# Ordering on the Scalar engine between the half-0 attention products and the second half's query feature writes into `rq`

A Trainium2 kernel in raw Bass, reviewed for correctness before it was run.

## The reference

~~~python
import numpy as np
import jax
import jax.numpy as jnp
def _softmax(x, axis=-1):
    return jax.nn.softmax(x, axis=axis)
def _gelu(x):
    return jax.nn.gelu(x, approximate=True)
def _silu(x):
    return jax.nn.silu(x)
def _sigmoid(x):
    return jax.nn.sigmoid(x)
def _layernorm(x, axis=-1, eps=1e-05):
    m = jnp.mean(x, axis=axis, keepdims=True)
    v = jnp.var(x, axis=axis, keepdims=True)
    return (x - m) / jnp.sqrt(v + eps)
def _scatter_add(tgt, idx, src, axis=0):
    return tgt.at[idx].add(src)
def _segment_sum(src, seg, n):
    return jax.ops.segment_sum(src, seg, n)
kernel_name = 'mk_prb_d1_jaxref_r4_6372e9'
def setup_inputs(seed: int=0):
    np.random.seed(seed)
    _w = jnp.asarray
    def _L0_attn_setup():
        import jax, jax.numpy as jnp
        import numpy as np
        EMBED_DIM = 256
        NUM_HEADS = 16
        HEAD_DIM = EMBED_DIM // NUM_HEADS
        NUM_FEATS = 64
        YAT_EPS = 0.1
        BATCH = 4
        SEQ = 1024
        def _spherical_features(x, projection):
            x_norm = x / (jnp.linalg.norm(x, axis=-1, keepdims=True) + 1e-08)
            proj = jnp.einsum('bhsd,hfd->bhsf', x_norm, projection)
            return jax.nn.relu(proj) + YAT_EPS
        key = jax.random.key(seed)
        ks = jax.random.split(key, 6)
        s = 1.0 / np.sqrt(EMBED_DIM)
        return {'x': jax.random.normal(ks[0], (BATCH, SEQ, EMBED_DIM), jnp.float32), 'Wq': jax.random.normal(ks[1], (EMBED_DIM, EMBED_DIM), jnp.float32) * s, 'bq': jnp.zeros((EMBED_DIM,), jnp.float32), 'Wk': jax.random.normal(ks[2], (EMBED_DIM, EMBED_DIM), jnp.float32) * s, 'bk': jnp.zeros((EMBED_DIM,), jnp.float32), 'Wv': jax.random.normal(ks[3], (EMBED_DIM, EMBED_DIM), jnp.float32) * s, 'bv': jnp.zeros((EMBED_DIM,), jnp.float32), 'Wo': jax.random.normal(ks[4], (EMBED_DIM, EMBED_DIM), jnp.float32) * s, 'bo': jnp.zeros((EMBED_DIM,), jnp.float32), 'projection': jax.random.normal(ks[5], (NUM_HEADS, NUM_FEATS, HEAD_DIM), jnp.float32)}
    _L0_attn_in = _L0_attn_setup()
    def _L0_ffn_setup():
        import jax, jax.numpy as jnp
        import numpy as np
        NUM_EXPERTS = 8
        TOP_K = 2
        CAP_RATIO = 1.25
        INIT_STD = 0.02
        key = jax.random.key(seed)
        k1, k2, k3, k4 = jax.random.split(key, 4)
        B, T, H, F = (4, 512, 256, 1024)
        x = jax.random.normal(k1, (B, T, H), jnp.float32)
        router_w = jax.random.normal(k2, (NUM_EXPERTS, H), jnp.float32) * INIT_STD
        w1 = jax.random.normal(k3, (NUM_EXPERTS, H, F), jnp.float32) * INIT_STD
        w2 = jax.random.normal(k4, (NUM_EXPERTS, F, H), jnp.float32) * INIT_STD
        return {'x': x, 'router_w': router_w, 'w1': w1, 'w2': w2}
    _L0_ffn_in = _L0_ffn_setup()
    _d = {'L0_attn_x': _L0_attn_in['x'], 'L0_attn_Wq': _L0_attn_in['Wq'], 'L0_attn_bq': _L0_attn_in['bq'], 'L0_attn_Wk': _L0_attn_in['Wk'], 'L0_attn_bk': _L0_attn_in['bk'], 'L0_attn_Wv': _L0_attn_in['Wv'], 'L0_attn_bv': _L0_attn_in['bv'], 'L0_attn_Wo': _L0_attn_in['Wo'], 'L0_attn_bo': _L0_attn_in['bo'], 'L0_attn_projection': _L0_attn_in['projection'], 'L0_ffn_router_w': _L0_ffn_in['router_w'], 'L0_ffn_w1': _L0_ffn_in['w1'], 'L0_ffn_w2': _L0_ffn_in['w2']}
    _x0 = _d['L0_attn_x']
    _d['L0_attn_x'] = jax.random.normal(jax.random.fold_in(jax.random.key(seed), 1), (8, 1024, 256), dtype=_x0.dtype)
    del _x0
    return _d
def reference(L0_attn_x, L0_attn_Wq, L0_attn_bq, L0_attn_Wk, L0_attn_bk, L0_attn_Wv, L0_attn_bv, L0_attn_Wo, L0_attn_bo, L0_attn_projection, L0_ffn_router_w, L0_ffn_w1, L0_ffn_w2):
    def _L0_attn_ref(x, Wq, bq, Wk, bk, Wv, bv, Wo, bo, projection):
        import jax, jax.numpy as jnp
        import numpy as np
        EMBED_DIM = 256
        NUM_HEADS = 16
        HEAD_DIM = EMBED_DIM // NUM_HEADS
        NUM_FEATS = 64
        YAT_EPS = 0.1
        BATCH = 4
        SEQ = 1024
        def _spherical_features(x, projection):
            x_norm = x / (jnp.linalg.norm(x, axis=-1, keepdims=True) + 1e-08)
            proj = jnp.einsum('bhsd,hfd->bhsf', x_norm, projection)
            return jax.nn.relu(proj) + YAT_EPS
        b, s, _ = x.shape
        def heads(t):
            return jnp.transpose(t.reshape(b, s, NUM_HEADS, HEAD_DIM), (0, 2, 1, 3))
        Q = heads(x @ Wq + bq)
        K = heads(x @ Wk + bk)
        V = heads(x @ Wv + bv)
        Qp = _spherical_features(Q, projection)
        Kp = _spherical_features(K, projection)
        KV = jnp.einsum('bhsf,bhsd->bhfd', Kp, V)
        QKV = jnp.einsum('bhsf,bhfd->bhsd', Qp, KV)
        K_sum = jnp.sum(Kp, axis=2)
        normalizer = jnp.einsum('bhsf,bhf->bhs', Qp, K_sum)[..., None]
        normalizer = jnp.maximum(normalizer, 1e-06)
        out = QKV / normalizer
        out = jnp.transpose(out, (0, 2, 1, 3)).reshape(b, s, EMBED_DIM)
        return out @ Wo + bo
    def _L0_ffn_ref(x, router_w, w1, w2):
        import jax, jax.numpy as jnp
        import numpy as np
        NUM_EXPERTS = 8
        TOP_K = 2
        CAP_RATIO = 1.25
        INIT_STD = 0.02
        B, T, H = x.shape
        E, K = (NUM_EXPERTS, TOP_K)
        xf = x.reshape(-1, H)
        N = xf.shape[0]
        P = N * K
        capacity = int(CAP_RATio * N * K / E) + 1 if False else int(CAP_RATIO * N * K / E) + 1
        logits = xf @ router_w.T
        probs = jax.nn.softmax(logits, axis=-1)
        k_probs, k_idx = jax.lax.top_k(probs, K)
        k_probs = k_probs / jnp.sum(k_probs, axis=-1, keepdims=True)
        flat_e = k_idx.reshape(-1)
        onehot = jax.nn.one_hot(flat_e, E, dtype=jnp.int32)
        rank = jnp.take_along_axis(jnp.cumsum(onehot, axis=0) - 1, flat_e[:, None], axis=1)[:, 0]
        keep = rank < capacity
        slot = jnp.minimum(rank, capacity - 1)
        token_id = jnp.arange(P) // K
        dispatched = jnp.where(keep[:, None], xf[token_id], 0.0)
        buf = jnp.zeros((E, capacity, H), x.dtype).at[flat_e, slot].add(dispatched)
        h = jax.nn.silu(jnp.einsum('ech,ehf->ecf', buf, w1))
        out_buf = jnp.einsum('ecf,efh->ech', h, w2)
        pair_out = out_buf[flat_e, slot] * keep[:, None].astype(x.dtype)
        combined = jnp.sum(pair_out.reshape(N, K, H) * k_probs[..., None], axis=1)
        return combined.reshape(B, T, H) + x
    x = L0_attn_x
    xn = _layernorm(x, axis=-1)
    x = x + _L0_attn_ref(xn, L0_attn_Wq, L0_attn_bq, L0_attn_Wk, L0_attn_bk, L0_attn_Wv, L0_attn_bv, L0_attn_Wo, L0_attn_bo, L0_attn_projection) + _L0_ffn_ref(xn, L0_ffn_router_w, L0_ffn_w1, L0_ffn_w2)
    return x
_drawn_inputs = setup_inputs
def setup_inputs(seed=0):
    import zlib
    import numpy as np
    out = dict(_drawn_inputs(seed))
    spreads = {'L0_attn_bq': (0.0, 0.8),
     'L0_attn_bk': (0.0, 0.8),
     'L0_attn_bv': (0.0, 0.1),
     'L0_attn_bo': (0.0, 0.1)}
    factors = {'L0_attn_Wq': 5.889, 'L0_attn_Wk': 5.289, 'L0_attn_Wv': 2.89, 'L0_attn_projection': 8.0}
    for name, (base, spread) in spreads.items():
        noise = np.random.default_rng([zlib.crc32(name.encode()), seed]).standard_normal(out[name].shape)
        drawn = base * np.exp(spread * noise) if base else spread * noise
        out[name] = jnp.asarray(drawn.astype(out[name].dtype))
    for name, factor in factors.items():
        out[name] = (out[name] * factor).astype(out[name].dtype)
    return out
~~~

## The kernel before

This version failed with a data race:

~~~text
RaceCondition: Single-core race (core 0)
WRITE(area) without proper synchronization with prior op READ(area) which is PE instruction #609, but this WRITE is only synchronized with PE instructions through #600.
Prior Instruction I-3842 :  PE Matmult out=[dt.float32@bank1_set:[[512, 128], [1, 34]]] in=[dt.float16@area_set+68080:[[92992, 128], [1, 34]], dt.float16@area_set+58400:[[92992, 128], [1, 128]]] start_tensor_calc=False stop_tensor_calc=False tile_size=(128, 128) tile_position=(0, 0) 
Current Instruction I-782 : ACT Activation wait:S[feat_filled]>=25 out=[dt.float16@area_set+58016:[[92992, 128], [1, 512]]] in=[dt.float32@bank2_set:[[512, 128], [1, 512]], 0, 1, 0] func=ActivationFunctionType.Relu  update:S[feat_relu]++1
~~~

Parts that the change does not touch are left out, as marked.

~~~python
from contextlib import ExitStack
import concourse.bass as bass
from concourse import mybir
P = 128
B, S, D = 8, 1024, 256
H, HD, F = 16, 16, 64
E, TOPK, FF = 8, 2, 1024
N = B * S
CAP = int(1.25 * N * TOPK / E) + 1
NT = S // P
HT = NT // 2
HS = HT * P
KC = D // P
PAIRS = H // 2
KVW = 2 * (HD + 1)
WCOLS = 3 * D + E
TS = 256
MT = (N * TOPK + E * (TS - 1)) // TS
RROWS = -(-CAP // TS) * TS
TRASH = E * RROWS
DUMP = TRASH + TS
META_ROWS = DUMP + N * TOPK
GRP = 8
XR = 4
HALVES = 5
XT = 4
NG = -(-MT // GRP)
LASTG = MT - (NG - 1) * GRP
assert LASTG >= 5 and NG > 2
W_SCALE = 16.0
R_SCALE = 256.0
H_SCALE = 64.0
P_SCALE = 1.0 / 16.0
EPSF = 0.1 * P_SCALE
MAGIC = 1597463007.0
F32, F16, I32, U32 = mybir.dt.float32, mybir.dt.float16, mybir.dt.int32, mybir.dt.uint32
ALU = mybir.AluOpType
ACT = mybir.ActivationFunctionType
AX = mybir.AxisListType
PASSES = ((0, 0), (0, 1), (1, 0))
LANES = ((0, 1), (2, 3))
# ... lines 42 to 45 left out
BODY = (attn("rank", "vsum", "kvT") + prep("xT0", "xT1") + attn("cn", "ab0", "ab1", "ab2", "ab3") + prep("xT2", "xT3")
        + attn("ab4", "ab5", "ab6", "ab7") + prep("v0", "v1", "nrm0", "v2", "nrmT0", "v3") + attn("oT0", "oT1", "out0", "out1")
        + attn("oT2", "oT3") + prep("v4", "v5") + attn("out2", "out3") + prep("v6", "nrm1", "v7", "nrmT1"))
PREP = [u for u in BODY if u[0] == "prep"]
TAIL = [u for u in BODY if u[0] == "attn"]
PER = {"prep": len(PREP), "attn": len(TAIL)}
NTH = {use: n + 1 for part in (PREP, TAIL) for n, use in enumerate(part)}
RANK_AT = {"body": 3, "tail": 1}
SMALL_BANKS = 3
BIG_BANKS = 4
ACT_READS = {"xT0", "xT1", "xT2", "xT3", "oT0", "oT1", "oT2", "oT3", "nrm0", "nrm1", "vsum", "cn"} | {f"v{t}" for t in range(NT)}
QK_USES, FEAT_USES, QF_USES = 2 * 4, 2 * NT + 2 * PAIRS, 2 * PAIRS
# ... lines 58 to 62 left out
SEQ = ([(u[0], u[1], 0) for u in PREP]
       + [(u[0], u[1], b + (u[0] == "prep")) for b in range(B - 1) for u in BODY]
       + [(u[0], u[1], B - 1) for u in TAIL])
SLOT = {use: n for n, use in enumerate(SEQ)}
# ... lines 67 to 84 left out
def moe_attention(nc, x, Wq, bq, Wk, bk, Wv, bv, Wo, bo, proj_t, router_t, w1, w2, out):
    xrows = x.rearrange("b s d -> (b s) d")
    orows = out.rearrange("b s d -> (b s) d")
    xs = nc.dram_tensor("xn_split", [N + P, 2 * D], F16, kind="Internal").ap()
    meta = nc.dram_tensor("slot_table", [META_ROWS, 2], I32, kind="Internal").ap()
    wsplit = nc.dram_tensor("experts_split", [E, P, 4, 2, 1024], F16, kind="Internal").ap()
    with ExitStack() as ctx:
        def sb(name, shape, dt):
            return ctx.enter_context(nc.sbuf_tensor(name, shape, dt))
        def sem(name):
            return ctx.enter_context(nc.semaphore(name))
        bank = [ctx.enter_context(nc.psum_tensor(f"bank{i}", [P, 512], F32)) for i in range(8)]
# ... lines 97 to 120 left out
        AREA = 16384 + 166528 + 3072
        EXPERT = 4 * 2 * 1024
# ... lines 123 to 232 left out
        xs_stored = [sem(f"xs_stored{i}") for i in range(2)]
        prep_filled, attn_filled = sem("prep_filled"), sem("attn_filled")
        prep_read, attn_read = sem("prep_read"), sem("attn_read")
        prep_taken, attn_taken = sem("prep_taken"), sem("attn_taken")
        filled = {"prep": prep_filled, "attn": attn_filled}
        read = {("prep", "dve"): prep_read, ("attn", "dve"): attn_read, ("prep", "act"): prep_taken, ("attn", "act"): attn_taken}
        qk_filled = sem("qk_filled")
# ... lines 240 to 274 left out
        def small_ap(phase, part, name, b, eng=None):
# ... lines 276 to 279 left out
            return small[i]
        def nth(part, name, b):
            return b * PER[part] + NTH[(part, name)]
        def wait_read(eng, part, name, b, wait=None):
# ... lines 284 to 297 left out
                src = w1_rows[bass.ds(e * D + c * P, P), :]
                dst = w_raw[c % 2]
            else:
                src = w2_rows[bass.ds(e * FF + (c - 2) * 4 * P, 4 * P), :].rearrange("(c p) d -> p c d", p=P)
                dst = w_raw[c % 2].rearrange("p (c d) -> p c d", c=4)
            if c >= 2:
                hold(sp, w_lo, e * 4 + c - 1)
            sp.dma_start(dst, src).then_inc(w_in[c % 2], 16)
        def w_store(sp, e, c):
            dst = ws_rows[bass.ds(e * P, P), c, :]
            hold(sp, w_lo, e * 4 + c + 1)
            sp.dma_start(dst, w_st[c % 2].rearrange("p h n -> p (h n)")).then_inc(w_out[c % 2], 16)
        def x_load(sp, b, half):
            src = xrows[b * S + half * HS:b * S + half * HS + HS, :].rearrange("(t p) d -> p t d", p=P)
            n = 2 * b + half - HALVES
            if n >= 0:
                wait_read(sp, "attn", f"out{2 * (n % 2) + 1}", n // 2)
            if b > 0:
                sp.wait_ge(x_loaded[half], b * 16)
            sp.dma_start(x_in(b, half), src).then_inc(x_loaded[half], 16)
        def xs_store(sp, b, half):
            dst = xs[bass.ds(b * S + half * HS, HS), :].rearrange("(t p) n -> p t n", p=P)
            hold(sp, xl_split, b * 2 + half + 1)
            sp.dma_start(dst, xhl[half].rearrange("p t h n -> p t (h n)")).then_inc(xs_stored[half], 16)
        def out_store(sp, b, k):
            dst = orows[bass.ds(b * S + k * 2 * P, 2 * P), :].rearrange("(t p) d -> p t d", p=P)
            wait_read(sp, "attn", f"out{k}", b, hold)
            sp.dma_start(dst, osb[k % 2]).then_inc(out_stored[k % 2], 16)
        def sp_turn(sp, b, phase, x_next=True):
            body = phase == "body"
            if body and x_next:
                x_load(sp, b + 2, 0)
            if body:
                xs_store(sp, b + 1, 0)
            w_store(sp, b, 0)
            w_load(sp, b, 2)
            if body:
                xs_store(sp, b + 1, 1)
            w_store(sp, b, 1)
            w_load(sp, b, 3)
            w_store(sp, b, 2)
            if body:
                w_load(sp, b + 1, 0)
            out_store(sp, b, 0)
            out_store(sp, b, 1)
            if body and x_next:
                x_load(sp, b + 2, 1)
            out_store(sp, b, 2)
            out_store(sp, b, 3)
            w_store(sp, b, 3)
            if body:
                w_load(sp, b + 1, 1)
        def rows_turn(sp, t):
            sp.wait_ge(rows_in[t % XR], (t // XR + 1) * 32)
            if t >= XT:
                sp.wait_ge(mh_filled, (t - XT) * 4 + 4)
            for a in range(2):
                sp.dma_start_transpose(moe_xT[t % XT][:, :, a * P:(a + 1) * P], xg[:, t % XR, a, :]).then_inc(rows_turned[t % XT], 16)
        @block.sync
        def _(sp):
            for half in range(2):
                x_load(sp, 0, half)
            for n, w in enumerate((Wq, Wk, Wv)):
                sp.dma_start(raw_w[:, :, n * D:(n + 1) * D], w.rearrange("(k p) n -> p k n", p=P)).then_inc(weights_loaded, 16)
            sp.dma_start(raw_w[:, :, 3 * D:], router_t.rearrange("(k p) n -> p k n", p=P)).then_inc(weights_loaded, 16)
            sp.dma_start(raw_o, Wo.rearrange("(k p) n -> p k n", p=P)).then_inc(weights_loaded, 16)
            sp.dma_start(bv_col[:, :], bv.rearrange("(k p) -> p k", p=P), allow_slow_non_contiguous=True).then_inc(weights_loaded, 16)
            sp.dma_start(bo_row, bo.rearrange("(a n) -> a n", a=1)).then_inc(weights_loaded, 16)
            for n, v_ in enumerate((bq, bk)):
                sp.dma_start(bqk[:, n, :], v_.rearrange("(k p) -> p k", p=P),
                             allow_slow_non_contiguous=True).then_inc(weights_loaded, 16)
            sp.wait_ge(proj_zeroed, 1)
            per_head = proj_t.rearrange("(m l) d f -> l d m f", m=KC)
            for l in range(H // KC):
                sp.dma_start(raw_p[l * HD:(l + 1) * HD, :, l * F:(l + 1) * F], per_head[l]).then_inc(proj_loaded, 16)
            sp.wait_ge(slots_cleared, 1)
            sp.dma_start(meta[0:DUMP, :].rearrange("(p a) c -> p (a c)", p=P), clear[:, 0:2 * DUMP // P]).then_inc(table_cleared, 16)
            sp.dma_start(xs[N:N + P, :], zero_rows).then_inc(zero_stored, 16)
            sp.wait_ge(consts_ready, 1)
            for half in range(2):
                x_load(sp, 1, half)
                xs_store(sp, 0, half)
                w_load(sp, 0, half)
            sp.wait_ge(bias_split, 1)
            for hl in range(2):
                for side in range(2):
                    sp.dma_start(bo_two[hl:hl + 1, side * D:(side + 1) * D], bo_hl[0:1, hl, :]).then_inc(bias_placed, 16)
            sp_turn(sp, 0, "body")
            for b in range(1, B - 2):
                sp_turn(sp, b, "body")
            sp_turn(sp, B - 2, "body", x_next=False)
            for n in range(2):
                sp.wait_ge(w_out[n], 16 * 2 * (E - 1))
            for e in range(E):
                if e == 1:
                    sp_turn(sp, B - 1, "tail")
                    for n in range(2):
                        sp.wait_ge(w_out[n], 16 * 2 * E)
                    wait_read(sp, "attn", "out3", B - 1)
                    for n in range(2):
                        sp.wait_ge(out_stored[n], 16 * 2 * B)
                    sp.wait_ge(meta_stored, 16 * TOPK * NT * B)
                    sp.wait_ge(tab_ready, 1)
                if e > 0:
                    sp.wait_ge(experts_in, 16 * e)
                sp.dma_start(we[:, e * EXPERT:(e + 1) * EXPERT],
                             wsplit[e].rearrange("p c h n -> p (c h n)")).then_inc(experts_in, 16)
                if e > 0:
                    rows_turn(sp, e - 1)
            sp.wait_ge(experts_in, 16 * E)
            for t in range(E - 1, MT):
                rows_turn(sp, t)
        def w_high(act, e, c, first=False):
            hold(act, w_in[c % 2], (e * 2 + c // 2 + 1) * 16)
            if not (first and c < 2):
                hold(act, w_out[c % 2], (e * 2 + c // 2) * 16)
            nc.scalar.activation(w_raw[c % 2], w_raw[c % 2], ACT.Copy, scale=R_SCALE).then_inc(w_scaled, 1)
            hold(act, w_scaled, e * 4 + c + 1)
            nc.scalar.activation(w_st[c % 2][:, 0, :], w_raw[c % 2], ACT.Copy).then_inc(w_hi, 1)
        def qk_read_half(act, b, half, n0=0, n1=4):
            for n in range(n0, n1):
                side, m = n // 2, n % 2
                act.wait_ge(qk_filled, b * QK_USES + half * 4 + n + 1)
                nc.scalar.activation(sq[:, side, m, :], big[n][:, :], ACT.Square,
                                     bias=bqk_w[:, side, m:m + 1]).then_inc(qk_squared, 1)
                nc.scalar.activation((q_hl, k_hl)[side][half][:, m, 0, :], big[n][:, :], ACT.Identity,
                                     bias=bqk_w[:, side, m:m + 1]).then_inc(qk_high, 1)
        def k_relu(act, b, g):
            for j in range(4):
                n = g * 4 + j
                act.wait_ge(feat_filled, b * FEAT_USES + n + 1)
                if j == 0 and g >= 2:
                    act.wait_ge(kv_tile_done, b * NT + 2 * (g - 1))
                nc.scalar.activation(rk[g % 2][:, :, :, j * P:(j + 1) * P],
                                     big[j][:, :].rearrange("p (t m f) -> p t m f", t=2, m=KC), ACT.Relu).then_inc(feat_relu, 1)
        def q_relu(act, b, half):
            for p_ in range(PAIRS):
                n = 2 * NT + half * PAIRS + p_
                act.wait_ge(feat_filled, b * FEAT_USES + n + 1)
                nc.scalar.activation(rq[:, p_, 0, :], big[n % BIG_BANKS][:, :], ACT.Relu).then_inc(feat_relu, 1)
        def take(act, phase, part, name, b):
            act.wait_ge(filled[part], nth(part, name, b))
            return small_ap(phase, part, name, b)
        def xn_high(act, b, half, first=False):
            if not first:
                hold(act, xs_stored[half], b * 16)
            act.wait_ge(xn_ready, b * 2 + half + 1)
            nc.scalar.copy(xhl[half][:, :, 0, :], xn).then_inc(xn_split, 1)
        def xT_copy(act, phase, b, half):
            for j in range(2):
                src = f16(take(act, phase, "prep", f"xT{2 * half + j}", b)).rearrange("p (t c q) -> p c t q", t=2, c=4)
                dst = xT[half].rearrange("p c (t q) -> p c t q", q=P)[:, :, 2 * j:2 * j + 2, :]
                nc.scalar.copy(dst, src).then_inc(prep_taken, 1)
        def v_copy(act, phase, b, t):
            nc.scalar.copy(v32[:, t, :], take(act, phase, "prep", f"v{t}", b)[:, 0:D + E]).then_inc(prep_taken, 1)
        def squares_copy(act, phase, b, half):
            nc.scalar.copy(nT, take(act, phase, "prep", f"nrm{half}", b)[:, :]).then_inc(prep_taken, 1)
        def resid_rows(act, b, half):
            act.wait_ge(resid_scales, b * 2 + 2)
            x_rows = x_in(b, half)
            for t in range(HT):
                n = half * HT + t
                ins = nc.scalar.activation(x_rows[:, t, :], x_rows[:, t, :], ACT.Identity, bias=shift[:, n:n + 1],
                                           scale=grow[:, n:n + 1])
            ins.then_inc(resid_ready, 1)
        def last_copies(act, phase, b):
            v_copy(act, phase, b, HT + 2)
            squares_copy(act, phase, b, 1)
            v_copy(act, phase, b, HT + 3)
        def o_hi(act, b, half):
            act.wait_ge(o_ready, b * 2 + half + 1)
            nc.scalar.copy(o_hl.rearrange("p t l (h d) -> p l t h d", h=H)[:, 0], nd[half][:, :, :, 0:HD]).then_inc(o_high, 1)
        def oT_copy(act, phase, b, half):
            for j in range(2):
                src = f16(take(act, phase, "attn", f"oT{2 * half + j}", b)).rearrange("p (t c q) -> p t c q", t=2, c=4)
                nc.scalar.copy(oT[:, 2 * j:2 * j + 2], src).then_inc(attn_taken, 1)
        def act_turn(act, b, phase, first=False):
            body = phase == "body"
            k_relu(act, b, 0)
            w_high(act, b, 0, first)
            k_relu(act, b, 1)
            act.wait_ge(gate_in, b + 1)
            nc.scalar.activation(eg, dl, ACT.Exp, scale=1.0 / R_SCALE).then_inc(gate_exp, 1)
            k_relu(act, b, 2)
            w_high(act, b, 1, first)
            k_relu(act, b, 3)
            if body:
                xn_high(act, b + 1, 0)
            nc.scalar.copy(cs_b.rearrange("p h d -> p (h d)"), take(act, phase, "attn", "vsum", b)[:, 0:H * (HD + 1)]) \
                .then_inc(attn_taken, 1)
            q_relu(act, b, 0)
            if body:
                xT_copy(act, phase, b + 1, 0)
            nc.scalar.copy(cn_b.rearrange("p h d -> p (h d)"), take(act, phase, "attn", "cn", b)[:, 0:H * (HD + 1)]) \
                .then_inc(attn_taken, 1)
            if body:
                xn_high(act, b + 1, 1)
            w_high(act, b, 2)
            if not body:
                w_high(act, b, 3)
            q_relu(act, b, 1)
            if body:
                xT_copy(act, phase, b + 1, 1)
                qk_read_half(act, b + 1, 0, 0, 2)
            o_hi(act, b, 0)
            if body:
                qk_read_half(act, b + 1, 0, 2, 4)
                v_copy(act, phase, b + 1, 0)
                v_copy(act, phase, b + 1, 1)
                squares_copy(act, phase, b + 1, 0)
                v_copy(act, phase, b + 1, 2)
                v_copy(act, phase, b + 1, 3)
            oT_copy(act, phase, b, 0)
            o_hi(act, b, 1)
            if body:
                resid_rows(act, b + 1, 0)
                qk_read_half(act, b + 1, 1, 0, 4)
                w_high(act, b, 3)
                resid_rows(act, b + 1, 1)
            oT_copy(act, phase, b, 1)
            if body:
                v_copy(act, phase, b + 1, HT)
                v_copy(act, phase, b + 1, HT + 1)
                last_copies(act, phase, b + 1)
        def silu(act, t, u, first):
            for j in range(4):
                act.wait_ge(mh_filled, t * 4 + j + 1)
                if not first:
                    act.wait_ge(mh_split, t * 4 + j - 3)
                nc.scalar.activation(h32[j].rearrange("p a b -> p (a b)"), big[j][:, :], ACT.Silu,
                                     scale=1.0 / R_SCALE).then_inc(mh_silu, 1)
        def y_scale(act, t, u, first):
            act.wait_ge(my_filled, t + 1)
            if not first:
                act.wait_ge(added, (t - 1) * 32)
            yb = bank[6 + u % 2]
            for a in range(2):
                nc.scalar.activation(y_sb[u % 2][:, a, :], yb[:, a * D:(a + 1) * D], ACT.Copy,
                                     scale=mt[:, u % GRP, a, 1:2].bitcast(F32)).then_inc(my_read, 1)
        @block.scalar
        def _(act):
            for half in range(2):
                xn_high(act, 0, half, first=True)
                if half == 0:
                    xT_copy(act, "first", 0, 0)
            act.wait_ge(w_ready, 1)
            qk_read_half(act, 0, 0, 0, 2)
            xT_copy(act, "first", 0, 1)
            qk_read_half(act, 0, 0, 2, 4)
            v_copy(act, "first", 0, 0)
            v_copy(act, "first", 0, 1)
            squares_copy(act, "first", 0, 0)
            v_copy(act, "first", 0, 2)
            v_copy(act, "first", 0, 3)
            qk_read_half(act, 0, 1)
            v_copy(act, "first", 0, HT)
            v_copy(act, "first", 0, HT + 1)
            last_copies(act, "first", 0)
            for half in range(2):
                resid_rows(act, 0, half)
            act_turn(act, 0, "body", first=True)
            for b in range(1, B - 1):
                act_turn(act, b, "body")
            act_turn(act, B - 1, "tail")
            wait_read(act, "attn", "out3", B - 1)
            for n in range(2):
                act.wait_ge(out_stored[n], 16 * 2 * B)
                act.wait_ge(w_out[n], 16 * 2 * E)
            def group(g, first=False, last=False):
                for u in range(LASTG if last else GRP):
                    silu(act, g * GRP + u, u, first and u == 0)
                    if not (first and u == 0):
                        y_scale(act, g * GRP + u - 1, u - 1 + GRP, first and u <= 2)
            group(0, first=True)
            for g in range(1, NG - 1):
                group(g)
            group(NG - 1, last=True)
            y_scale(act, MT - 1, LASTG - 1, False)
        def qk_project(pe, b, half, first):
            for n in range(4):
                t = half * 4 + n
                side, m = n // 2, n % 2
                if half == 1:
                    pe.wait_ge(qk_split, b * QK_USES + n + 1)
                elif not first:
                    pe.wait_ge(qf_split, (b - 1) * QF_USES + 12 + n + 1)
                if n == 0:
                    wait_read(pe, "prep", f"xT{2 * half + 1}", b)
                for i, (wl, xl) in enumerate(PASSES):
                    for k in range(KC):
                        c0 = side * D + m * P
                        mm = nc.tensor.matmul(big[n][:, :], w_hl[:, wl, k, c0:c0 + P], xT[half][:, xl * KC + k, :],
                                              start=(i == 0 and k == 0), stop=(i == 2 and k == KC - 1))
                mm.then_inc(qk_filled, 1)
        def x_transpose(pe, phase, b, half):
            pe.wait_ge(xl_split, b * 2 + half + 1)
            for j in range(2):
                dst = f16(small_ap(phase, "prep", f"xT{2 * half + j}", b, pe)).rearrange("p (t c q) -> p t c q", t=2, c=4)
                if j == 0:
                    pe.wait_ge(xn_split, b * 2 + half + 1)
                for tl in range(2):
                    for hl in range(2):
                        for k in range(KC):
                            mm = nc.tensor.transpose(dst[:, tl, hl * KC + k, :],
                                                     xhl[half][:, 2 * j + tl, hl, k * P:(k + 1) * P], ident16[:, :])
                mm.then_inc(prep_filled, 1)
        def v_project(pe, phase, b, t):
            half, tl = t // HT, t % HT
            dst = small_ap(phase, "prep", f"v{t}", b, pe)
            for i, (xl, wl) in enumerate(PASSES):
                for k in range(KC):
                    mm = nc.tensor.matmul(dst[:, 0:D + E], xT[half][:, xl * KC + k, tl * P:(tl + 1) * P],
                                          w_hl[:, wl, k, 2 * D:], start=(i == 0 and k == 0), stop=(i == 2 and k == KC - 1))
            mm.then_inc(prep_filled, 1)
        def square_sums(pe, phase, b, half):
            dst = small_ap(phase, "prep", f"nrm{half}", b, pe)
            pe.wait_ge(qk_squared, b * QK_USES + half * 4 + 4)
            for g in range(4):
                mm = nc.tensor.matmul(dst[32 * g:32 * g + 32, :], hsel[:, :], sq[:, g // 2, g % 2, :], start=True, stop=True)
            mm.then_inc(prep_filled, 1)
        def square_turn(pe, phase, b, half):
            dst = small_ap(phase, "prep", f"nrmT{half}", b, pe)
            wait_read(pe, "prep", f"nrm{half}", b)
            for t in range(HT):
                mm = nc.tensor.transpose(dst[:, t * P:(t + 1) * P], nT[:, t * P:(t + 1) * P], ident32[:, :])
            mm.then_inc(prep_filled, 1)
        def k_features(pe, b, g):
            if g % 2 == 0:
                pe.wait_ge(qk_split, b * QK_USES + g // 2 * 4 + 4)
            for lanes in LANES:
                for j in lanes:
                    n = g * 4 + j
                    if g == 0:
                        pe.wait_ge(qk_split, b * QK_USES + 4 + n + 1)
                    else:
                        pe.wait_ge(feat_relu, b * FEAT_USES + n - BIG_BANKS + 1)
                for tl in range(2):
                    tok = ((2 * g + tl) % HT) * P
                    for m in range(KC):
                        c = (tl * KC + m) * P
                        for i, (kl, pl) in enumerate(PASSES):
                            for j in lanes:
                                rows_ = slice(32 * j, 32 * j + 32)
                                mm = nc.tensor.matmul(big[j][:, c:c + P], k_hl[g // 2][rows_, m, kl, tok:tok + P],
                                                      p_hl[rows_, pl, m, j * P:(j + 1) * P], start=(i == 0), stop=(i == 2))
                                if tl == 1 and m == KC - 1 and i == 2:
                                    mm.then_inc(feat_filled, 1)
        def bias_project(pe):
            for i, (bl, wl) in enumerate(PASSES):
                for m in range(KC):
                    mm = nc.tensor.matmul(kvbank[0:1, 0:D], bv_hl[:, bl, m:m + 1], wo_hl[:, wl, m, :],
                                          start=(i == 0 and m == 0), stop=(i == 2 and m == KC - 1))
            mm.then_inc(bias_through, 1)
        def kv_sum(pe, b, t):
            if b == 0 and t == 0:
                pe.wait_ge(bias_split, 1)
            pe.wait_ge(feat_relu, b * FEAT_USES + t // 2 * 4 + 4)
            if t % HT == 0:
                pe.wait_ge(vp_ready, b * 2 + t // HT + 1)
            for m in range(KC):
                for s in range(2):
                    for j in range(4):
                        h = 8 * m + 2 * j + s
                        c = 2 * m + s
                        mm = nc.tensor.matmul(kvbank[32 * j:32 * j + 32, c * F:(c + 1) * F], vp[:, t, h, :],
                                              rk[t // 2 % 2][:, t % 2, m, (2 * j + s) * F:(2 * j + s + 1) * F],
                                              start=(t == 0 and c == 0), stop=(t == NT - 1), skip_group_check=True)
            mm.then_inc(kv_tile_done, 1)
        def q_features(pe, b, half, m):
            for lanes in LANES:
                for j in lanes:
                    n = 2 * NT + half * PAIRS + m * 4 + j
                    if half == 0 and m == 0:
                        pe.wait_ge(feat_relu, b * FEAT_USES + n - BIG_BANKS + 1)
                    else:
                        pe.wait_ge(qf_split, b * QF_USES + n - 2 * NT - BIG_BANKS + 1)
                for i, (pl, ql) in enumerate(PASSES):
                    for j in lanes:
                        rows_ = slice(32 * j, 32 * j + 32)
                        mm = nc.tensor.matmul(big[j][:, :], p_hl[rows_, pl, m, j * P:(j + 1) * P],
                                              q_hl[half][rows_, m, ql, :], start=(i == 0), stop=(i == 2))
                        if i == 2:
                            mm.then_inc(feat_filled, 1)
        def attend(pe, phase, b, t):
            half, tl = t // HT, t % HT
            dst = small_ap(phase, "attn", f"ab{t}", b, pe)
            if tl == 0:
                pe.wait_ge(qf_split, b * QF_USES + (half + 1) * PAIRS)
                pe.wait_ge(kv_split, b + 1)
            for p_ in range(PAIRS):
                for i, (rl, kl) in enumerate(PASSES):
                    mm = nc.tensor.matmul(dst[:, p_ * KVW:(p_ + 1) * KVW], rq[:, p_, rl, tl * P:(tl + 1) * P],
                                          kv_hl[:, kl, p_, :], start=(i == 0), stop=(i == 2))
            mm.then_inc(attn_filled, 1)
        def o_transpose(pe, phase, b, half):
            for j in range(2):
                dst = f16(small_ap(phase, "attn", f"oT{2 * half + j}", b, pe)).rearrange("p (t c q) -> p t c q", t=2, c=4)
                if j == 0:
                    pe.wait_ge(o_split, b * 2 + half + 1)
                for tl in range(2):
                    for hl in range(2):
                        for m in range(KC):
                            mm = nc.tensor.transpose(dst[:, tl, hl * KC + m, :],
                                                     o_hl[:, 2 * j + tl, hl, m * P:(m + 1) * P], ident16[:, :])
                mm.then_inc(attn_filled, 1)
        def o_project(pe, phase, b, half):
            for j in range(2):
# ... lines 705 to 709 left out
                for tl in range(2):
                    for i, (ol, wl) in enumerate(PASSES):
                        for m in range(KC):
                            mm = nc.tensor.matmul(dst[:, tl * D:(tl + 1) * D], oT[:, 2 * j + tl, ol * KC + m, :],
                                                  wo_hl[:, wl, m, :], start=False,
                                              stop=(tl == 1 and i == 2 and m == KC - 1))
                mm.then_inc(attn_filled, 1)
        def count_ranks(pe, phase, b):
            dst = small_ap(phase, "attn", "rank", b, pe)
# ... lines 719 to 721 left out
            for s in range(1, NT + 1):
                mm = nc.tensor.matmul(dst[:, s * E:(NT + 1) * E], ones16[:, :], m16f[:, 0:(NT + 1 - s) * E],
                                      start=False, stop=(s == NT), skip_group_check=True)
            mm.then_inc(attn_filled, 1)
        def pe_turn(pe, b, phase):
            body = phase == "body"
# ... lines 728 to 737 left out
            nc.tensor.matmul(dst[:, 0:H * (HD + 1)], cfeat[:, :], vsum.rearrange("p h d -> p (h d)"),
                             start=True, stop=True).then_inc(attn_filled, 1)
            kv_sum(pe, b, NT - 1)
            q_features(pe, b, 0, 0)
            dst = small_ap(phase, "attn", "kvT", b, pe)
            pe.wait_ge(kvt_copied, b + 1)
            for m in range(KC):
                mm = nc.tensor.transpose(dst[:, m * P:(m + 1) * P], kvt[:, m * P:(m + 1) * P], ident32[:, :])
            mm.then_inc(attn_filled, 1)
            q_features(pe, b, 0, 1)
            if body:
# ... lines 749 to 751 left out
            nc.tensor.matmul(dst[:, 0:PAIRS * KVW], cfeat[:, :], kvf.rearrange("p a c -> p (a c)"),
                             start=True, stop=True).then_inc(attn_filled, 1)
            for t in range(HT - 1):
                attend(pe, phase, b, t)
# ... lines 756 to 1034 left out
        def drain(dve, phase, part, name, b):
            dve.wait_ge(filled[part], nth(part, name, b))
            return small_ap(phase, part, name, b)
        def qk_halves(dve, b, half, n0=0, n1=4):
# ... lines 1039 to 1138 left out
        def attend_drain(dve, phase, b, t):
            src = drain(dve, phase, "attn", f"ab{t}", b)[:, 0:H * (HD + 1)].rearrange("p (h d) -> p h d", h=H)
            v.tensor_tensor(nd[t // HT][:, t % HT], src, nd[t // HT][:, t % HT], ALU.add).then_inc(attn_read, 1)
        def normalise(dve, b, half):
            wait_read(dve, "attn", f"ab{half * 4 + 3}", b)
            nq = norm[:, half, :, 0:2, :].rearrange("p t g e -> p t (g e)")
            cha.link(v.scalar_tensor_tensor(dn, nq, 1e-6 * P_SCALE * P_SCALE, nd[half][:, :, :, HD], ALU.mult, ALU.max))
# ... lines 1146 to 1212 left out
        def tile_table(dve):
            K = RROWS // TS
# ... lines 1215 to 1326 left out
def kernel(**inputs):
# ... lines 1328 to 1340 left out
    for name, value in layout.items():
        a = _np.ascontiguousarray(value)
        arrays[f"in_{name}_dram"] = a
        args.append(nc.dram_tensor(f"in_{name}_dram", a.shape, _mybir.dt.from_np(a.dtype), kind="ExternalInput").ap())
    args.append(nc.dram_tensor("out_0_dram", (B, S, D), _mybir.dt.float32, kind="ExternalOutput").ap())
# ... lines 1346 to 1349 left out
~~~

## The change

`rq` holds the query features of one half of the sequence. The Tensor engine reads them in `attend`, and the Scalar engine refills the buffer for the second half in `q_relu(act, b, 1)`. The last product of half 0 may be issued after the first feature group of half 1, so `feat_filled` alone does not show that `rq` is free. The change makes the Scalar engine wait on `attn_filled` for `ab3` of the same batch before it refills the buffer.

~~~diff
--- before.py
+++ after.py
@@ -494,8 +494,9 @@
                 xn_high(act, b + 1, 1)
             w_high(act, b, 2)
             if not body:
                 w_high(act, b, 3)
+            act.wait_ge(attn_filled, nth("attn", f"ab{HT - 1}", b))
             q_relu(act, b, 1)
             if body:
                 xT_copy(act, phase, b + 1, 1)
                 qk_read_half(act, b + 1, 0, 0, 2)
~~~

## The check

The check is the build for the chip, then a run in the instruction-level simulator with its race detector on. The run must end, and the outputs must be finite and agree with the reference within bounds. The ways it can end:

A. it passes
B. a data race: two accesses to the same memory (SBUF, PSUM or DRAM) that nothing orders, a PSUM bank conflict among them
C. a semaphore race: a wait that different increments can meet, or an increment or clear that is not ordered with a wait and can change what the wait sees
D. deadlock or hang: instructions wait on each other for ever, whether the build finds the cycle, the simulator stops, or the run times out
E. NaN or inf turns up in an output or on the way
F. wrong values: finite, but they differ from the reference by more than the check allows
G. a read of memory that was never written or still holds another tile's data, or an access out of bounds
H. the build refuses the kernel: no space, an operand or instruction that the hardware rules do not allow, or a check of the builder such as low-precision accumulation
I. the chip stops the program with an error

## The review, before the run

**The reported race.** The write starts at 58016 and covers 512 fp16 elements, which is `rq[:, 0, 0, :]`. The read starts at 58400, which is 384 further on, so `tl = 3`. With `start` and `stop` both false it is the second pass of pair 0 in `attend(3)`.

The wait `feat_filled >= 25` is met by `n = 24`, the first bank of `q_features(pe, b, 1, 0)`. After that increment the group issues one more matmul for lane 1 and six for lanes 2 and 3. Then `attend(3)` pass 0 is eight instructions on, and pass 1 is nine. 600 + 9 = 609, so `attend(3)` directly follows `q_features(1, 0)`. No second feature group lies between them, although those lines are not shown.

**Does the new wait close it?** `nth("attn", "ab3", b)` is `b * PER["attn"] + 8`. The attn uses run rank, vsum, kvT, cn, ab0, ab1, ab2, ab3, and the visible Tensor order fits this. `attend` puts its increment on its last matmul (`mm.then_inc(attn_filled, 1)`), after every pair and both `rl` planes. All eight writes of `q_relu(act, b, 1)` come after the wait on the in-order Scalar queue. The count only grows and only the Tensor engine raises it, so no other increment can meet the wait early.

**Low plane of `rq`.** The residual for half 1 needs the new high plane, so its writer must follow `feat_relu`. That increment now follows the `ab3` wait, so the order carries over. The writer is in lines not shown.

**Half 0 of the next batch.** `q_relu(b+1, 0)` waits for features that the Tensor engine issues after `ab7` of batch `b`. No added wait is needed there.

**Deadlock, the main new risk.** `ab3` must not depend on Scalar work after the wait.
- `q_features(1, 0)` needs `qf_split` at 5 to 8 within the batch. These are half-0 splits, fed by `q_relu(act, b, 0)`, which is earlier in the Scalar stream.
- `q_features(1, 1)` needs 9 to 12, which do depend on the delayed Relus. By the instruction count it comes after `ab3`.
- With three small banks in body order, ab0, ab1 and ab2 reuse the banks of xT0, xT1 and cn. All three are copied by the Scalar engine before the new wait. `ab3` reuses `ab0`, drained by the Vector engine.
- The Vector engine must therefore drain `ab0` before blocking on half-1 features. Its order is hidden, but the tool message helps: it names the `ab3` read as prior to the Relu, so at batch 0 `ab3` ran without that Relu.
- Later body batches use the same code. In the tail the predecessors are vsum, kvT, cn and ab0, again nothing later on the Scalar engine. The tail Vector order is the least visible point.

**Weight staging.** `w_high(act, b, 2)`, and in the tail `w_high(act, b, 3)`, stay ahead of the wait. The Sync engine's stores and loads see the same order as before.

**Big banks.** `q_features(1, 0)` still waits on `qf_split` before overwriting `big[j]`. The Relus only start later, and nothing rewrites `big[j]` until `qf_split` moves.

**Other Scalar buffers checked.**
- `rk` reuse waits on `kv_tile_done` at 2 and 4, matching tiles 0–1 and 2–3.
- `sq`, `nT`, `o_hl` and `oT` are rewritten only after a later filled count that the Tensor engine raises past their readers.

**Build and numerics.** `nth`, `attn_filled` and `HT` are in scope, and `"ab3"` is a valid key. Two waits before one activation already occur in `k_relu` and `xn_high`. No arithmetic, shape or dtype changes.

**Least trusted place.** The hidden Vector order around `attend_drain` and the half-1 split, in the tail above all. A second fault masked by the first race is also possible, since the previous run stopped in batch 0.

Chances: A 83%, B 7%, C 1%, D 5%, E 0.5%, F 2%, G 0.5%, H 0.5%, I 0.5%.

Forecast: A.

## The result

The version passed the check. It also gave the right result on a Trainium2 chip.

## Why

**The buffer `rq`.** The Scalar engine writes its high plane with `nc.scalar.activation(rq[:, p_, 0, :], ...)`. The Tensor engine reads both planes in `attend` through `rq[:, p_, rl, tl * P:(tl + 1) * P]`. One buffer serves both halves, so half 1 must not be written until `attend(3)`, the last product of half 0, has read it.

The earlier run shows that `feat_filled` did not give this order. Its message has a Relu that waits for 25, which is `n = 24`, the first bank of half 1. That ties the write only to PE instruction 600. After it come one matmul of lanes 0 and 1 and six of lanes 2 and 3, up to 607. Then 608 and 609 are passes 0 and 1 of the first pair in the next block. The address fits: 58400 − 58016 = 384 = 3 × 128, token tile 3. So the late reader is `attend(3)`, issued after `q_features` of half 1, `m = 0`.

**The new wait.** `act.wait_ge(attn_filled, nth("attn", f"ab{HT - 1}", b))` asks for `b * 20 + 8`, where `HT` is 4. The attn uses of a batch run rank, vsum, kvT, cn, ab0 to ab3, so `ab3` is the eighth. `attend` puts `mm.then_inc(attn_filled, 1)` on its last matmul, after all eight pairs and three passes. The Trainium skill, "PSUM — Partial Sum Buffer", states that an update attached to an engine instruction fires when that instruction completes. The wait stands before all eight Relus of `q_relu(act, b, 1)` on one in-order queue. The diff has no other line, so the two runs together decide that this wait removes the reported race.

**No cycle.** In Scalar order, `q_relu(act, b, 0)`, the `cn` copy and, in the body, the copies of xT0 and xT1 all come before the wait. In Tensor order, `attend(3)` comes after `q_features(1, 0)`. That block needs `qf_split` only up to 8 within the batch, which is half 0. So, as far as the printed waits show, `ab3` needs nothing that the Scalar engine does after the wait. The earlier message also names an `ab3` read as prior to the first half-1 Relu, which agrees with this. The passing run covers all eight batches, the tail included.

**Next batch.** `q_relu(act, b + 1, 0)` has no such wait. Its features are issued in the next `pe_turn`, after `ab7` on the same Tensor queue, so `feat_filled` is enough there.

**Slips that would break it (not run).**
- With `ab{HT - 2}` the wait would ask for `b * 20 + 7`, which is reached before `q_features(1, 0)`. The same race would remain.
- With `ab{HT}` the Scalar engine would wait for `attend(4)` before the half-1 Relus. In Tensor order `attend(4)` first waits for `qf_split` at `b * 16 + 16`, which counts half-1 splits. If those splits follow the Relus, as their role suggests, neither side could move.
- With the wait placed after `q_relu(act, b, 1)`, the writes would again be unordered.

**Not settled.** The writer of the low plane of `rq`, the Vector engine's order around `attend_drain`, and the choice of small bank are in lines left out. The pass shows that they work, not by which lines. No run shows what the wait costs in time.

## On a chip

A simulator pass leaves open whether the chip's real timing and leftover PSUM state give the same values; here one run on a Trainium2 chip gave the right result. That PSUM data and `has_written` bits persist from earlier kernels rests on the Trainium skill, "PSUM — Partial Sum Buffer"; that the new wait holds under any timing rests on the code, since it follows a completion increment on `ab3`.

## The review in hindsight

The review was right. The deciding step was the count "600 + 9 = 609, so `attend(3)` directly follows `q_features(1, 0)`". With the address offset of 384 it fixed both the reader that raced and the place of that reader on the Tensor queue. From there the semaphore value `b * PER["attn"] + 8` could be checked, and the deadlock question became a short list of what `ab3` needs.

The second useful step was to split the `qf_split` waits: 5 to 8 for `q_features(1, 0)` come from half 0, while 9 to 12 belong to a block after `ab3`. That closed the part of the deadlock risk that the printed lines show.

The doubt kept for the Vector order in the tail was fair, since those lines are left out. One small weakness is the line on `sq`, `nT`, `o_hl` and `oT`, which states their safety without quoting a wait.

## What to carry to other kernels

When a buffer is refilled for a second half, find the last reader of the first half in the reader's own issue order. Check that the refill waits on a count raised by the completion of that reader, or of a later instruction that cannot complete before it, because a count for the new data being ready may rise earlier. When such a wait is added, list everything the awaited instruction needs and confirm that none of it lies behind the wait on the waiting engine. The instruction numbers in a race message can be counted against the loops to name the exact reader.
